# A change to a kernel

A Trainium2 kernel in raw Bass. Each change is traced through the code before it is run; then its result is given, and at the end why.

## The inputs

From the reference program:

~~~python
kernel_name = 'mk_hybrid_d2_jaxref_r8_120c12'
~~~

The reference program's inputs, by name, type and shape:

~~~text
L0_attn_a_x: float32 [16, 256, 128]
L0_attn_a_conv1_w: float32 [512, 1, 5]
L0_attn_a_conv1_b: float32 [512]
L0_attn_a_conv2_w: float32 [128, 4, 5]
L0_attn_a_conv2_b: float32 [128]
L0_attn_a_ln0_g: float32 [128]
L0_attn_a_ln0_b: float32 [128]
L0_attn_a_Wq: float32 [4, 128, 128]
L0_attn_a_bq: float32 [4, 128]
L0_attn_a_Wk: float32 [4, 128, 128]
L0_attn_a_bk: float32 [4, 128]
L0_attn_a_Wv: float32 [4, 128, 128]
L0_attn_a_bv: float32 [4, 128]
L0_attn_a_lnA_g: float32 [4, 128]
L0_attn_a_lnA_b: float32 [4, 128]
L0_attn_a_W1: float32 [128, 512]
L0_attn_a_b1: float32 [512]
L0_attn_a_W2: float32 [512, 128]
L0_attn_a_b2: float32 [128]
L0_attn_a_ln2_g: float32 [128]
L0_attn_a_ln2_b: float32 [128]
L0_attn_b_w_qkv: float32 [384, 128]
L0_attn_b_w_proj: float32 [128, 128]
L0_ffn_router_w: float32 [8, 128]
L0_ffn_router_b: float32 [8]
L0_ffn_expert_w: float32 [8, 128, 128]
L0_ffn_expert_b: float32 [8, 128]
L1_attn_a_Wqkv: float32 [128, 384]
L1_attn_a_bqkv: float32 [384]
L1_attn_a_Wo: float32 [128, 128]
L1_attn_a_bo: float32 [128]
L1_attn_b_Wqkv: float32 [384, 128]
L1_attn_b_bqkv: float32 [384]
L1_attn_b_Wo: float32 [128, 128]
L1_attn_b_bo: float32 [128]
L1_attn_b_wq: float32 [8]
L1_attn_b_wk: float32 [8]
L1_ffn_gamma: float32 [128]
L1_ffn_beta: float32 [128]
L1_ffn_Wr: float32 [128, 8]
L1_ffn_br: float32 [8]
L1_ffn_W1: float32 [8, 128, 512]
L1_ffn_b1: float32 [8, 512]
L1_ffn_W2: float32 [8, 512, 128]
L1_ffn_b2: float32 [8, 128]
~~~

## The kernel

This version passes the check below. Parts that the changes do not touch are left out, as marked.

~~~python
from collections import namedtuple
from contextlib import ExitStack
import numpy as np
import concourse.bass as bass
from concourse import mybir
F32 = mybir.dt.float32
BF16 = mybir.dt.bfloat16
U32 = mybir.dt.uint32
I32 = mybir.dt.int32
ALU = mybir.AluOpType
ACT = mybir.ActivationFunctionType
AX = mybir.AxisListType
P = 128
# ... lines 14 to 16 left out
C = 128
NH = 16
HD = C // NH
# ... lines 20 to 25 left out
FJ = FF // P
E = 8
# ... lines 28 to 32 left out
HALF = B * NT // PARTS
SLOTS = 2 * P
# ... lines 35 to 38 left out
GR = 4
GROUPS = HALF // GR
def semaphores(nc, ctx, prefix, names):
    sems = {n: nc.alloc_semaphore(f"{prefix}_{n}") for n in names.split()}
    def clear():
        nc.clear_and_free_semaphores(list(sems.values()))
        nc.all_engine_barrier()
    ctx.callback(clear)
    return sems
def finished(eng, sem, n):
    if isinstance(n, int) and n < 0:
        return
    eng.wait_ge(sem, n + 1)
# ... lines 52 to 56 left out
def turn(nc, out, in_, ident):
    return nc.tensor.matmul(out, lhsT=in_, rhs=ident, start=True, stop=True, is_transpose=True)
def spread(ap, n):
    return ap.unsqueeze(len(ap.shape)).broadcast_to([*ap.shape, n])
# ... lines 61 to 63 left out
    U = 2
    steps = B // U
    M2 = N // 2
# ... lines 67 to 74 left out
    RING = 3
# ... lines 76 to 78 left out
        def sb(name, shape, dt=F32):
            return ctx.enter_context(nc.sbuf_tensor("cv_" + name, shape, dt))
# ... lines 81 to 83 left out
        w1 = sb("w1", [P, NG, P])
        v2 = sb("v2", [P, NG * 3 * NT])
        m2 = sb("m2", [P, GC])
        w2 = sb("w2", [P, NG, 3, RW])
# ... lines 88 to 103 left out
        HT, ident, PS = g["HT"], g["ident"], g["PS"]
        shelf = [nc.dram_tensor(f"turned{k}", (C, NT * SPAN), F32, kind="Internal").ap() for k in range(2)]
        kept = [t.rearrange("(g c) (t x) -> c g t x", c=GC, t=NT) for t in shelf]
        block = ctx.enter_context(nc.Block())
# ... lines 108 to 120 left out
        def _(sp):
            xd = g["x_dram"].rearrange("b (m p) c -> m b p c", p=NT)
            sp.dma_start(xp[:, 0:2 * U], xd[:, 0:2 * U]).then_inc(s["x_first"], 16)
            for dst, src in g["first_loads"]:
                sp.dma_start(dst, src).then_inc(s["w"], 16)
            for dst, src in weights:
                sp.dma_start(dst, src).then_inc(s["w"], 16)
            for q in range(1, 4):
                sp.dma_start(xp[:, 4 * q:4 * q + 4], xd[:, 4 * q:4 * q + 4]).then_inc(s["x_rest"], 16)
            for i in range(steps):
                sp.wait_ge(s["rT"], i + 1)
                if i >= 2:
                    sp.wait_ge(s[f"im{(i - 2) % RING}"], 16 * SH * ((i - 2) // RING + 1))
                sp.dma_start(shelf[i % 2], rT[:, i % 2].rearrange("c t x -> c (t x)")).then_inc(s["kept"], 16)
                sp.wait_ge(s["kept"], 16 * (i + 1))
                if i >= RING:
                    sp.wait_ge(s["cy"], SETS * (i - RING + 1))
                for k in range(SH):
                    at, par = divmod(k, NT)
                    sp.dma_start(im[GC * k:GC * (k + 1), i % RING, :, 0:SPAN - 2],
                                 kept[i % 2][:, :, par, at:at + SPAN - 2]).then_inc(s[f"im{i % RING}"], 16)
                if i == 1:
                    for dst, src in g["loads"]:
                        sp.dma_start(dst, src).then_inc(s["later"], 16)
            sp.wait_ge(s["later"], 16 * len(g["loads"]))
# ... lines 146 to 357 left out
def linear_phase(nc, g):
    U = 4
    K = B * L
    with ExitStack() as ctx:
        s = semaphores(nc, ctx, "la", "zero pkv pq kv q k qs ks kcs ksum kmean km kvm kvbd kv2 kv2s den dens z qc qsn out yz y "
                                      "stats mv ve nm rstd shift un unt h blank late rows")
        def sb(name, shape, dt=F32):
            return ctx.enter_context(nc.sbuf_tensor("la_" + name, shape, dt))
# ... lines 366 to 391 left out
        HT, ident, PS = g["HT"], g["ident"], g["PS"]
        A = [PS[:, 2 * u, :] for u in range(U)]
        D = [PS[:, 2 * u + 1, :] for u in range(U)]
        block = ctx.enter_context(nc.Block())
# ... lines 396 to 404 left out
        def _(sp):
            xd = g["x_dram"].rearrange("b (h p) c -> p b h c", p=P)
            sp.dma_start(g["X"][:, :, :, :], xd).then_inc(s["late"], 16)
            for dst, src in g["late_loads"]:
                sp.dma_start(dst, src).then_inc(s["late"], 16)
            sp.wait_ge(s["blank"], 1)
            for u in range(PARTS):
                rows = g["xs"][u].rearrange("(k p f) c -> k p (f c)", p=P, f=SLOTS // P)
                for k in range(TILES):
                    sp.dma_start(rows[k], blank[:, :]).then_inc(s["rows"], 16)
            sp.wait_ge(s["late"], 16 * (len(g["late_loads"]) + 1))
            sp.wait_ge(s["rows"], 16 * PARTS * TILES)
# ... lines 417 to 641 left out
def ffn_phase(nc, g):
    U = 2
    steps = B // U
    with ExitStack() as ctx:
        s = semaphores(nc, ctx, "ff", "zero fixed tick atick h0 up gl down y yt stats mv vareps rstd un ug ub x")
        def sb(name, shape, dt=F32):
            return ctx.enter_context(nc.sbuf_tensor("ff_" + name, shape, dt))
# ... lines 649 to 658 left out
        X, HT, ident, PS = g["X"], g["HT"], g["ident"], g["PS"]
# ... lines 660 to 666 left out
        block = ctx.enter_context(nc.Block())
# ... lines 668 to 676 left out
        def _(pool):
            pool.memset(half[:, :, :], -0.5).then_inc(s["zero"], 1)
            pool.memset(eps[:, :, :], LN_EPS_A).then_inc(s["zero"], 1)
            pool.wait_ge(s["zero"], 2)
            pool.memset(g["parts"][:, :, :, :, :, :], 0.0).then_inc(s["fixed"], 1)
            pool.memset(g["va"][:, :, :, :, HD:], 1.0).then_inc(s["fixed"], 1)
            pool.wait_ge(s["fixed"], 2)
            pool.memset(g["parts"][:, :, :, 1, :, 3 * HD:3 * HD + 2], 1.0).then_inc(s["fixed"], 1)
            def step(i, par, next1, next2):
                pool.wait_ge(s["mv"], i + 1)
                pool.tensor_tensor(ve[:, :, :], mv[:, :, :, 1], eps[:, :, :], ALU.add).then_inc(s["vareps"], 1)
                pool.wait_ge(s["vareps"], i + 1)
                pool.tensor_tensor(rstd[:, :, :], ve[:, :, :], half[:, :, :], ALU.pow).then_inc(s["rstd"], 1)
                all_un = un[:, :, :, :].rearrange("p u h c -> p (u h) c")
                pool.wait_ge(s["un"], i + 1)
                pool.tensor_tensor(all_un, all_un, gain, ALU.mult).then_inc(s["ug"], 1)
            rounds(pool, step)
# ... lines 694 to 723 left out
        def _(pe):
            def first(i, par, u):
                pe.wait_ge(s["h0"], i * U + u + 1)
                finished(pe, s["gl"], (i - 1) * U + u)
                for j in range(FJ):
                    last = pe.matmul(up[u][:, j, :], lhsT=g["W1"][:, j * P:(j + 1) * P], rhs=h[:, par, u, :],
                                     start=True, stop=True)
                last.then_inc(s["up"], 1)
            def second(i, par, u):
                pe.wait_ge(s["gl"], i * U + u + 1)
                for j in range(FJ):
                    last = pe.matmul(D[u][:, 0:N], lhsT=g["W2"][:, j, :], rhs=gl[:, par, u, j, :],
                                     start=(j == 0), stop=(j == FJ - 1))
                last.then_inc(s["down"], 1)
            def step(i, par, next1, next2):
                for u in range(U):
                    if next1:
                        first(i + 1, 1 - par, u)
                    second(i, par, u)
                finished(pe, s["un"], i - 1)
                for u in range(U):
                    pe.wait_ge(s["y"], i * U + u + 1)
                    for t in range(NT):
                        last = turn(nc, T[u][:, t * P:(t + 1) * P], y[:, u, t * P:(t + 1) * P], ident[:, :])
                    last.then_inc(s["yt"], 1)
            for u in range(U):
                first(0, 0, u)
            rounds(pe, step)
        @block.scalar
        def _(act):
            act.preload_act_table_set("gelu_and_others")
            act.activation(g["identb"][:, :], ident[:, :], ACT.Copy)
            act.activation(g["trib"][:, :], g["tri"][:, 0, 0:P], ACT.Copy)
            def load(i, par):
                held(act, s["y"], (i - 1) * U - 1, s["atick"])
                for u in range(U):
                    act.activation(h[:, par, u, :], hv[:, i, u, :], ACT.Copy).then_inc(s["h0"], 1)
            def hidden(i, par):
                for u in range(U):
                    act.wait_ge(s["up"], i * U + u + 1)
                    for j in range(FJ):
                        last = act.activation(gl[:, par, u, j, :], up[u][:, j, :], ACT.Gelu, bias=g["b1"][:, j:j + 1])
                    last.then_inc(s["gl"], 1)
            def step(i, par, next1, next2):
                if next1:
                    hidden(i + 1, 1 - par)
                if next2:
                    load(i + 2, par)
            load(0, 0)
            load(1, 1)
            hidden(0, 0)
            rounds(act, step)
def moe0_phase(nc, g, name):
    U = 2
    steps = B // U
    EB = E // 2
# ... lines 780 to 782 left out
    with ExitStack() as ctx:
        s = semaphores(nc, ctx, name, "zero tick stats mv vareps rstd nm shift r rt rT lg lgb mx d eq rank best hot sum ex w ws wst "
                                      "wsT bias bx acc all side ptick part added")
        def sb(nm, shape, dt=F32):
            return ctx.enter_context(nc.sbuf_tensor(name + nm, shape, dt))
# ... lines 788 to 805 left out
        X, ident, PS = g["X"], g["ident"], g["PS"]
# ... lines 807 to 811 left out
        block = ctx.enter_context(nc.Block())
# ... lines 813 to 896 left out
                v.tensor_tensor(ht, ht, first, ALU.mult).then_inc(s["rank"], 1)
                beside(10)
                v.wait_ge(s["rank"], i + 1)
                v.tensor_reduce(mt, ht, AX.X, ALU.max).then_inc(s["best"], 1)
# ... lines 901 to 910 left out
                v.tensor_tensor(ht, ht, spread(wt, E), ALU.mult).then_inc(s["ws"], 1)
# ... lines 912 to 1007 left out
        def _(act):
            def prepare_r(i):
                finished(act, s["rt"], i - 1)
                act.wait_ge(s["shift"], i + 1)
                for u in range(U):
                    for h in range(NT):
                        last = act.activation(r[:, u, h, :], xv[:, i, u, h, :], ACT.Identity, bias=shift[:, u, h:h + 1],
                                              scale=rstd[:, u, h:h + 1])
# ... lines 1016 to 1036 left out
            def weigh(i, par, h):
                for u in range(U):
                    act.wait_ge(s["all"], ((i * NT + h) * 2 + 1) * U + u + 1)
                    for e in range(EB):
                        act.activation(side[:, par, e, u, h, :], Y[u][:, 1, e * C:(e + 1) * C], ACT.Copy,
                                       scale=hot[:, par, u, h, EB + e:EB + e + 1]).then_inc(s["side"], 1)
            def step(i, par, ahead):
                act.wait_ge(s["ws"], i + 1)
# ... lines 1045 to 1050 left out
                if ahead:
                    prepare_wsT(i + 1)
# ... lines 1053 to 1062 stand in the diff
    KEYED = 3 * HD
    ROWS = KEYED + (2 if keep_max else 0)
    HN = NH // 2
    PAIRS = NH // 2
    normed = norm_eps is not None
    if keep_max:
        AHEAD0, AHEAD1, AHEAD2 = 4, 3, 2
        NSB, EXPS = 3, 1
# ... lines 1071 to 1082 left out
    else:
        AHEAD0, AHEAD1, AHEAD2 = 3, 2, 1
        NSB, EXPS = 4, 2
# ... lines 1086 to 1098 left out
    with ExitStack() as ctx:
# ... lines 1100 to 1106 stand in the diff
        eps = sb("eps", [P, NT])
# ... lines 1108 to 1133 left out
        X, ident, PS = g["X"], g["ident"], g["PS"]
        parts, va, identb, trib = g["parts"], g["va"], g["identb"], g["trib"]
        wqkv, wo = g[name + "_wqkv"], g[name + "_wo"]
        SB = [PS[:, i, :] for i in range(NSB)]
        if keep_max:
            MB = PS[:, 3:5, :]
            OB, M0, M1 = PS[:, 5, :], PS[:, 6, :], PS[:, 7, :]
            bank_qkv, bank_k, bank_q = (M1, M0), M1, M0
# ... lines 1142 to 1147 stand in the diff
        def lane(h):
            return RW * (h % S)
# ... lines 1150 to 1159 stand in the diff
                pool.tensor_tensor(ve[:, :], mv[:, :, 1], eps[:, :], ALU.add).then_inc(s["vareps"], 1)
# ... lines 1161 to 1302 left out
        def _(v):
# ... lines 1304 to 1462 left out
            def route_step(b, h):
# ... lines 1464 to 1473 left out
                if b == LAST_UNIT + 1:
                    if h == 13:
                        route.count(v, 0)
                    if h == 15:
# ... lines 1478 to 1488 stand in the diff
                    take_q(0)
# ... lines 1490 to 1496 left out
                if b == 1 and not keep_max:
# ... lines 1498 to 1503 stand in the diff
                    if j == 0:
# ... lines 1505 to 1521 left out
        def _(pe):
# ... lines 1523 to 1566 left out
            def scores(b, j):
# ... lines 1568 to 1573 left out
                for t in range(NT):
                    lo = t * P if causal else 0
                    at = N if t else 0
                    for h in (2 * j, 2 * j + 1):
# ... lines 1578 to 1581 left out
                        if t == NT - 1:
# ... lines 1583 to 1588 stand in the diff
                    pe.wait_ge(s["oT0"], b + 1)
# ... lines 1590 to 1686 left out
            def step_plain(b):
                for h in range(NH):
# ... lines 1689 to 1722 left out
                    if h == AT["proj"] and b:
# ... lines 1724 to 1729 stand in the diff
                prepare_qkv(0, 1)
# ... lines 1731 to 1752 left out
            else:
# ... lines 1754 to 1763 stand in the diff
                prepare_qkv(1, 1)
# ... lines 1765 to 1772 left out
        def _(act):
# ... lines 1774 to 1792 left out
            def exps(b, h):
                act.wait_ge(s["sc"], b * NH + h + EXPS)
                finished(act, s["pv"], (b * NH + h - RING) // S * S + S - 1)
                if EXPS == 1:
                    act.activation(prob[:, h % RING, 0:n_prob], SB[(b * NH + h) % NSB][:, 0:n_prob], ACT.Exp,
                                   scale=scale).then_inc(s["exp"], 1)
# ... lines 1799 to 1860 left out
                prepare_rT(1)
# ... lines 1862 to 1870 stand in the diff
        return ctx.enter_context(nc.sbuf_tensor(name + nm, shape, dt))
    half = sb("half", [P, GR])
    plus = sb("plus", [P, GR])
    minus = sb("minus", [P, GR])
    eps = sb("eps", [P, GR])
# ... lines 1876 to 1888 left out
    nT = sb("nT", [P, 2, GR * P])
    lg = sb("lg", [P, HALF, E])
# ... lines 1891 to 1897 stand in the diff
    ca = sb("ca", [P, 8 + HALF, E], BF16)
    cb = sb("cb", [P, 8 + HALF, E], BF16)
    gt = sb("gt", [P, E, MOST])
# ... lines 1901 to 1906 left out
    pf = sb("pf", [P, 2, HALF])
# ... lines 1908 to 1920 stand in the diff
    def clear(pool):
# ... lines 1922 to 1926 left out
        for t in (ab, ca, cb):
# ... lines 1928 to 1936 stand in the diff
    def stats(v, i):
        for t in range(i * GR, (i + 1) * GR):
            last = v.bn_stats(st[:, t // HALF, t % HALF, :], xg[:, t, :])
        last.then_inc(s["stats"], 1)
    def aggr(v, i):
        v.wait_ge(s["stats"], i + 1)
# ... lines 1943 to 1945 left out
    def root(pool, i, step):
# ... lines 1947 to 1970 left out
    def scaled(act, i, side):
        u, _ = part(i)
# ... lines 1973 to 1980 left out
        u, _ = part(i)
# ... lines 1982 to 2011 left out
    def choose(v, u, part):
# ... lines 2013 to 2027 left out
        if part == 2:
            v.wait_ge(s["q2"], u + 1)
            finished(v, s["p1"], u - 1)
            v.tensor_tensor(h1[:, :, :], pr[:, :, :], spread(s1[:, u, :], E), ALU.is_equal).then_inc(s["eq"], 1)
            v.wait_ge(s["eq"], u + 1)
            v.tensor_tensor(h1[:, :, :], h1[:, :, :], first, ALU.mult).then_inc(s["rank1"], 1)
            v.wait_ge(s["rank1"], u + 1)
            v.tensor_reduce(mx[:, :], h1[:, :, :], AX.X, ALU.max).then_inc(s["best"], 1)
            v.wait_ge(s["best"], u + 1)
# ... lines 2037 to 2049 stand in the diff
            v.tensor_reduce(mx[:, :], h2[:, :, :], AX.X, ALU.max).then_inc(s["best2"], 1)
            v.wait_ge(s["best2"], u + 1)
            v.tensor_tensor(h2[:, :, :], h2[:, :, :], spread(mx[:, :], E), ALU.is_equal).then_inc(s["hot2"], 1)
            v.wait_ge(s["hot2"], u + 1)
            finished(v, s["rank"], u - 1)
# ... lines 2055 to 2061 stand in the diff
        v.wait_ge(s["zero"], 9)
        v.tensor_tensor(ca[:, 8:, :], ab[:, 8:, :], ab[:, 7:7 + HALF, :], ALU.add).then_inc(s["c1"], 1)
        v.wait_ge(s["c1"], u + 1)
        v.tensor_tensor(cb[:, 8:, :], ca[:, 8:, :], ca[:, 6:6 + HALF, :], ALU.add).then_inc(s["c2"], 1)
        v.wait_ge(s["c2"], u + 1)
# ... lines 2067 to 2073 stand in the diff
        pe.wait_ge(s["c8"], u + 1)
        finished(pe, s["rb"], u - 1)
        pe.matmul(M[:, 0:HALF * E], lhsT=trinb[:, :], rhs=ab[:, 8:, :].rearrange("p t e -> p (t e)"),
                  start=True, stop=False)
        pe.matmul(M[:, 0:HALF * E], lhsT=onesb[:, :], rhs=cb[:, 8:, :].rearrange("p t e -> p (t e)"),
                  start=False, stop=True)
        pe.matmul(M[:, HALF * E:HALF * E + E], lhsT=onesb[:, :], rhs=cb[:, 7 + HALF, :],
                  start=True, stop=True).then_inc(s["rank"], 1)
    def place(v, u, part, M):
        rank = M[:, 0:HALF * E].rearrange("p (t e) -> p t e", e=E)
        total = M[:, HALF * E:HALF * E + E]
        many = g["many"][:, :].unsqueeze(1).broadcast_to([P, E, MOST])
# ... lines 2086 to 2088 left out
            v.tensor_tensor(gt[:, :, :], spread(total, MOST), many, ALU.is_gt).then_inc(s["gt"], 1)
            v.wait_ge(s["gt"], u + 1)
            finished(v, s["base"], u - 1)
            v.tensor_reduce(na[:, 8:], gt[:, :, :], AX.X, ALU.add).then_inc(s["many"], 1)
            v.wait_ge(s["many"], u + 1)
            v.tensor_tensor(nb[:, 8:], na[:, 8:], na[:, 7:7 + E], ALU.add).then_inc(s["e1"], 1)
# ... lines 2095 to 2106 left out
        if part == 1:
# ... lines 2108 to 2113 left out
            v.tensor_scalar(te[:, u, :], tef[:, :], float(E - 1), None, ALU.min).then_inc(s["te"], 1)
            v.wait_ge(s["f2"], u + 1)
            v.tensor_reduce(pf[:, 1, :], t2[:, :, :], AX.X, ALU.add).then_inc(s["p2"], 1)
            v.wait_ge(s["f1"], u + 1)
            v.tensor_reduce(pf[:, 0, :], h1[:, :, :], AX.X, ALU.add).then_inc(s["p1"], 1)
            v.wait_ge(s["p2"], u + 1)
            v.wait_ge(s["p1"], u + 1)
            v.tensor_copy(pos[:, u], pf[:, :, :]).then_inc(s["pos"], 1)
    def scatter(pool, u, t, k):
        if t == 0 and k == 0:
            pool.wait_ge(s["pos"], u + 1)
# ... lines 2125 to 2158 stand in the diff
        yt_rows = [rows.rearrange("(i h p) c -> p i h c", h=T2, p=P) for rows in ys]
        XT = PS[:, 0, :]
        UP = [[PS[:, 1 + 2 * k + j, :] for j in range(2)] for k in range(2)]
        DN = PS[:, 5, :]
        M, M2 = PS[:, 6, :], PS[:, 7, :]
# ... lines 2164 to 2171 stand in the diff
                u, i = divmod(q, TILES)
                if i == 0:
                    sp.wait_ge(o["te"], u + 1)
# ... lines 2175 to 2180 stand in the diff
                finished(sp, s["xt"], q - RING)
                sp.dma_start(xin[:, q % RING], xt_rows[u][:, i]).then_inc(s[f"x{q % RING}"], 16)
            def store(q):
                sp.wait_ge(s["y"], q + 1)
                sp.dma_start(yt_rows[q // TILES][:, q % TILES], yo[:, q % RING]).then_inc(s[f"y{q % RING}"], 16)
# ... lines 2186 to 2200 left out
        def _(pool):
            def gather(u):
                for k in range(RING):
                    pool.wait_ge(s[f"y{k}"], 16 * (((u + 1) * TILES - 1 - k) // RING + 1))
                for t in range(HALF):
                    finished(pool, s["cm"], u * HALF + t - GY)
                    for k in range(2):
                        pool.indirect_dma_start(gy[:, (u * HALF + t) % GY, k, :], None, ys[u],
                                                bass.IndirectOffsetOnAxis(ap=pos[:, u, k, t:t + 1], axis=0))\
                            .then_inc(s[f"g{(u * HALF + t) % GY}"], 16)
            for i in range(GROUPS, 2 * GROUPS):
                for step in range(3):
                    route.root(pool, i, step)
            for at in range(2 * HALF):
                pool.wait_ge(s["down"], 8 + at // 3)
                route.scatter(pool, 1, at // 2, at % 2)
            gather(0)
            if out is not None:
# ... lines 2219 to 2233 stand in the diff
                for j in range(HJ, FJ):
# ... lines 2235 to 2243 stand in the diff
                v.wait_ge(s["cm1"], u * HALF + t + 1)
                v.scalar_tensor_tensor(out=x, in0=gy[:, (u * HALF + t) % GY, 1, :], scalar=s2[:, u, t:t + 1], in1=x,
                                       op0=ALU.mult, op1=ALU.add).then_inc(s["cm"], 1)
            def aside(q):
                if 1 <= q <= GROUPS:
# ... lines 2249 to 2260 left out
                    route.count(v, 1)
# ... lines 2262 to 2289 stand in the diff
            if out is not None:
                for t in range(HALF):
# ... lines 2292 to 2314 stand in the diff
                for h in range(T2):
                    last = turn(nc, XT[:, h * P:(h + 1) * P], xin[:, q % RING, h, :], ident[:, :])
# ... lines 2317 to 2323 stand in the diff
                        at = (k * HJ + j) * P
                        last = pe.matmul(UP[q % 2][k][:, j * SLOTS:(j + 1) * SLOTS], lhsT=wr[:, q % RING, at:at + P],
                                         rhs=xT[:, q % 2, :], start=True, stop=True)
                    last.then_inc(s[("up0", "up1")[k]], 1)
            def down(q):
                finished(pe, s["y"], q - 1)
                pe.wait_ge(s["ra"], q + 1)
                pe.wait_ge(s["rv"], q + 1)
                for h in range(T2):
                    for j in range(FJ):
                        at = FF + FJ + j * C
                        last = pe.matmul(DN[:, h * C:(h + 1) * C], lhsT=hid[:, q % 2, j, h * P:(h + 1) * P],
                                         rhs=wr[:, q % RING, at:at + C], start=(j == 0), stop=(j == FJ - 1))
                last.then_inc(s["down"], 1)
            def aside(q):
# ... lines 2339 to 2363 stand in the diff
            for q in range(Q):
# ... lines 2365 to 2368 left out
                down(q)
                aside(q)
# ... lines 2371 to 2380 stand in the diff
                act.activation(xT[:, q % 2, :], XT[:, 0:SLOTS], ACT.Identity, bias=g["beta"][:, 0:1],
                               scale=g["gamma"][:, 0:1]).then_inc(s["xT"], 1)
            def relu(q):
                act.wait_ge(s["up0"], q + 1)
                finished(act, s["down"], q - 2)
                for j in range(HJ):
# ... lines 2387 to 2398 stand in the diff
                        route.scaled(act, GROUPS + 2 + q, side)
                if q < GROUPS:
# ... lines 2401 to 2409 stand in the diff
                    route.scaled(act, i, side)
            relu(0)
            take_in(1)
            for q in range(Q):
                if q + 1 < Q:
# ... lines 2415 to 2421 stand in the diff
        def sb(name, shape, dt=F32):
            return ctx.enter_context(nc.sbuf_tensor(name, shape, dt))
        g = {"x_dram": d["x"]}
        g["X"] = sb("X", [P, B, NT, C])
        g["HT"] = sb("HT", [P, B, N])
        g["PS"] = ctx.enter_context(nc.psum_tensor("PS", [P, 8, 512], F32))
# ... lines 2428 to 2430 left out
        g["trib"] = sb("trib", [P, P], BF16)
# ... lines 2432 to 2438 stand in the diff
        def const(name, shape, when="loads"):
            g[name] = sb("k_" + name, shape)
            full = g[name][tuple(slice(None) for _ in shape)]
            g[when].append((full, d[name]))
        const("ident", [P, P], "first_loads")
# ... lines 2444 to 2447 left out
        conv_phase(nc, g)
# ... lines 2449 to 2464 stand in the diff
            sparse_phase(nc, g, "m1b", route, out)
# ... lines 2466 to 2479 left out
def tables():
# ... lines 2481 to 2499 left out
    t["many"] = np.tile(np.arange(MOST, dtype=np.float32) * SLOTS, (P, 1))
# ... lines 2501 to 2505 left out
    w1 = w1.reshape(ng, gc, MULT, TAPS)
# ... lines 2507 to 2511 left out
    w2 = w2.reshape(ng, gc, MULT, TAPS)
# ... lines 2513 to 2578 left out
~~~

## The check

Each version is built for the chip and then run in the instruction-level simulator with its race detector on. The run must end, and the outputs must be finite and agree with the reference within bounds. A version can fail by a data race, a semaphore race, a deadlock, NaN or inf, wrong values, a read of memory that it has not written, or a refusal by the build. The simulator fills memory that was never written with NaN and refuses most reads of bytes that still belong to an earlier tile.

## Change 1, to the kernel above

~~~diff
--- before.py
+++ after.py
@@ -1053,10 +1053,10 @@
                 if i + 2 < steps:
                     prepare_r(i + 2)
             rounds(prepare, step)
-Routing = namedtuple("Routing", "s rb1 ones8 ws s1 s2 pos te clear consts stats aggr root residual scaled turn_rows take_rows "
+Routing = namedtuple("Routing", "s s1 s2 pos te clear consts stats aggr root residual scaled turn_rows take_rows "
                                 "logits biased choose exps count ranks place scatter")
 def attention_phase(nc, g, name, scale=1.0, norm_eps=None, weights=False, bias=False, causal=False, keep_max=False,
-                    deflate=False, route=None, tail=False):
+                    deflate=False, route=None, tail=False, table=False):
     G = 4
     S = NH // G
     RING = 8
@@ -1100,7 +1100,8 @@
         s = semaphores(nc, ctx, name, "zero consts stats mv vareps rstd r rt rT qkv0 qkv1 raw0 raw sq ss sse ln root nwa "
                                       "nwb nwc rn unit wn hi lo kt qt kT qT top mx seg nhi0 nhi1 nlo0 nlo1 turn0 turn1 qh0 "
                                       "qh1 sc exp tri pv oT0 oT1 ot den y vsq vv vmax vinv yv dot dotv vd yd yt yT proj xb x"
-                                      + " tg0 tg1 tg2 tg3 tg4 tg5 tcm1 tcm" * tail)
+                                      + " tg0 tg1 tg2 tg3 tg4 tg5 tcm1 tcm" * tail
+                                      + " rb0 rb1 cps cs tps vconst vtab" * table)
         def sb(nm, shape, dt=F32):
             return ctx.enter_context(nc.sbuf_tensor(name + nm, shape, dt))
         half = sb("half", [P, NT])
@@ -1142,6 +1143,11 @@
         else:
             OB, M0, M1, M2 = PS[:, 4, :], PS[:, 5, :], PS[:, 6, :], PS[:, 7, :]
             bank_qkv, bank_k, bank_q = (M2, M2), M2, M1
+        if table:
+            rb1 = sb("rb1", [P, E, FJ, E])
+            ones8 = sb("ones8", [E, E])
+            cs = sb("cs", [E, C])
+            vconst = sb("vconst", [E, C])
         block = ctx.enter_context(nc.Block())
         def heads(ap):
             return ap.rearrange("p t (n d) -> p t n d", d=HD)
@@ -1150,10 +1156,19 @@
         def steps(step):
             for b in range(B):
                 step(b)
+        if table:
+            @block.sync
+            def _(sp):
+                sp.wait_ge(s["vconst"], 1)
+                sp.dma_start(g["vtab"], vconst[:, :].unsqueeze(1).broadcast_to([E, P, C])).then_inc(s["vtab"], 16)
+                sp.wait_ge(s["vtab"], 16)
         @block.gpsimd
         def _(pool):
             pool.memset(half[:, :], -0.5).then_inc(s["zero"], 1)
             pool.memset(eps[:, :], LN_EPS).then_inc(s["zero"], 1)
+            if table:
+                pool.memset(ones8[:, :], 1.0).then_inc(s["rb0"], 1)
+                pool.memset(rb1[:, :, :, :], 0.0).then_inc(s["rb0"], 1)
             pool.wait_ge(s["zero"], 2)
             def prepare_rstd(b):
                 pool.wait_ge(s["mv"], b + 1)
@@ -1478,11 +1493,26 @@
                         route.place(v, 0, 0, M1)
                 if b == LAST_UNIT + 2 and h == 8:
                     route.place(v, 0, 1, M1)
+            def bias_rows():
+                v.wait_ge(s["rb0"], 2)
+                for e in range(E):
+                    last = v.tensor_scalar(rb1[:, e, :, e], g["b1e"][:, e, :], 0.0, None, ALU.max)
+                last.then_inc(s["rb1"], 1)
+            def constant_rows():
+                v.wait_ge(s["cps"], 1)
+                v.tensor_tensor(cs[:, :], OB[0:E, 0:C], g["b2e"][:, :], ALU.add).then_inc(s["cs"], 1)
+                v.wait_ge(s["cs"], 1)
+                v.tensor_tensor(vconst[:, :], g["b2e"][:, :], cs[:, :], ALU.subtract).then_inc(s["cs"], 1)
+                v.wait_ge(s["cs"], 2)
+                v.wait_ge(s["tps"], 1)
+                v.tensor_tensor(vconst[:, :], vconst[:, :], OB[0:E, C:2 * C], ALU.add).then_inc(s["vconst"], 1)
             for b in range(2):
                 prepare_stats(b)
                 prepare_aggr(b)
                 if not keep_max:
                     prepare_r(b)
+            if table:
+                bias_rows()
             for b in range(2):
                 prepare_raw(b)
                 if keep_max and b == 1:
@@ -1498,6 +1528,8 @@
                     prepare_r(2)
                 if b == 0 and not keep_max:
                     take_q(0)
+                    if table:
+                        constant_rows()
             if keep_max:
                 for j in range(PAIRS):
                     prepare_max(0, j)
@@ -1583,6 +1615,8 @@
                             last.then_inc(s["sc"], 1)
             def products(b, gg):
                 if gg == 0:
+                    if table and b == 0:
+                        pe.wait_ge(s["vconst"], 1)
                     finished(pe, s["oT1"], b - 1)
                     pe.wait_ge(s["raw"], b + 1)
                 if gg == G // 2:
@@ -1724,6 +1758,18 @@
                         if b + AHEAD2 < B:
                             pe.wait_ge(s["qT"], b + AHEAD2 + 1)
                         complete_proj(b - 1)
+            def zero_rows(part):
+                if part == 0:
+                    pe.wait_ge(s["rb1"], 1)
+                    for e in range(E):
+                        for j in range(FJ):
+                            last = pe.matmul(OB[0:E, 0:C], lhsT=rb1[:, e, j, :], rhs=g["W2e"][:, e, j, :],
+                                             start=(e == 0 and j == 0), stop=(e == E - 1 and j == FJ - 1))
+                    last.then_inc(s["cps"], 1)
+                else:
+                    pe.wait_ge(s["cs"], 1)
+                    pe.matmul(OB[0:E, C:2 * C], lhsT=ones8[:, :], rhs=cs[:, :], start=True, stop=True)\
+                      .then_inc(s["tps"], 1)
             prepare_rt(0)
             if keep_max:
                 prepare_qkv(0, 0)
@@ -1754,10 +1800,14 @@
                 prepare_qkv(0, 0)
                 pe.wait_ge(s["raw0"], 1)
                 prepare_qkv(0, 1)
+                if table:
+                    zero_rows(0)
                 pe.wait_ge(s["raw"], 1)
                 turn_k(0)
                 turn_q(0)
                 prepare_rt(1)
+                if table:
+                    zero_rows(1)
                 pe.wait_ge(s["kT"], 1)
                 prepare_qkv(1, 0)
                 pe.wait_ge(s["raw0"], 2)
@@ -1862,9 +1912,9 @@
             steps(step)
             complete_oT(B - 1, 1)
             complete_yT(B - 1)
-def routing(nc, ctx, g, name, first_use=False):
+def routing(nc, ctx, g, name):
     s = semaphores(nc, ctx, name + "r", "zero stats mv vareps rstd v1 v2 v3 rstd2 v4 v5 v6 cols n xr nt nT lgm lgb mx d ex sum rsum p q2 eq "
-                                        "rank1 best hot1 rest mx2 eq2 rank2 best2 hot2 both ws c1 c2 c4 c8 rank gt many e1 "
+                                        "rank1 best hot1 rest mx2 eq2 rank2 best2 hot2 both c1 c2 c4 c8 rank gt many e1 "
                                         "e2 end base rb f1 p1 f2 p2 pos ge tef te sc0 sc1 consts")
     U = PARTS
     def sb(nm, shape, dt=F32):
@@ -1891,7 +1941,7 @@
     pr = sb("pr", [P, HALF, E])
     h1 = sb("h1", [P, HALF, E])
     h2 = sb("h2", [P, HALF, E])
-    ws = sb("ws", [P, U, HALF, E])
+    ws = sb("ws", [P, HALF, E])
     mx = sb("mx", [P, HALF])
     s1, s2, pos = g["s1"], g["s2"], g["pos"]
     ab = sb("ab", [P, 8 + HALF, E], BF16)
@@ -1908,13 +1958,11 @@
     ge = sb("ge", [P, TILES, E])
     tef = sb("tef", [P, TILES])
     te = sb("te", [P, U, TILES], I32)
-    rb1 = sb("rb1", [P, E, FJ, E]) if first_use else None
-    ones8 = sb("ones8", [E, E]) if first_use else None
     X, ident, xs = g["X"], g["ident"], g["xs"]
     xg = X[:, :, :, :].rearrange("p b h c -> p (b h) c")
     first = g["first"][:, :].unsqueeze(1).broadcast_to([P, HALF, E])
     bias = g["rb1"][:, :].unsqueeze(1).broadcast_to([P, GR, E])
-    ZEROED = 11 + 2 * first_use
+    ZEROED = 11
     def part(i):
         u, gi = divmod(i, GROUPS)
         return u, slice(gi * GR, (gi + 1) * GR)
@@ -1928,9 +1976,6 @@
             pool.memset(t[:, 0:8, :], 0.0).then_inc(s["zero"], 1)
         for t in (na, nb, nd):
             pool.memset(t[:, 0:8], 0.0).then_inc(s["zero"], 1)
-        if first_use:
-            pool.memset(ones8[:, :], 1.0).then_inc(s["zero"], 1)
-            pool.memset(rb1[:, :, :, :], 0.0).then_inc(s["zero"], 1)
         pool.wait_ge(s["zero"], ZEROED)
     def consts(act):
         act.activation(trinb[:, :], g["trin"][:, :], ACT.Copy).then_inc(s["consts"], 1)
@@ -2037,13 +2082,13 @@
             v.tensor_tensor(h1[:, :, :], h1[:, :, :], spread(mx[:, :], E), ALU.is_equal).then_inc(s["hot1"], 1)
         if part == 3:
             v.wait_ge(s["hot1"], u + 1)
-            v.scalar_tensor_tensor(out=ws[:, u], in0=h1[:, :, :], scalar=-2.0, in1=pr[:, :, :],
+            v.scalar_tensor_tensor(out=ws[:, :, :], in0=h1[:, :, :], scalar=-2.0, in1=pr[:, :, :],
                                    op0=ALU.mult, op1=ALU.add).then_inc(s["rest"], 1)
             v.wait_ge(s["rest"], u + 1)
-            v.tensor_reduce(s2[:, u, :], ws[:, u], AX.X, ALU.max).then_inc(s["mx2"], 1)
+            v.tensor_reduce(s2[:, u, :], ws[:, :, :], AX.X, ALU.max).then_inc(s["mx2"], 1)
             v.wait_ge(s["mx2"], u + 1)
             finished(v, s["f2"], u - 1)
-            v.tensor_tensor(h2[:, :, :], ws[:, u], spread(s2[:, u, :], E), ALU.is_equal).then_inc(s["eq2"], 1)
+            v.tensor_tensor(h2[:, :, :], ws[:, :, :], spread(s2[:, u, :], E), ALU.is_equal).then_inc(s["eq2"], 1)
             v.wait_ge(s["eq2"], u + 1)
             v.tensor_tensor(h2[:, :, :], h2[:, :, :], first, ALU.mult).then_inc(s["rank2"], 1)
             v.wait_ge(s["rank2"], u + 1)
@@ -2055,7 +2100,7 @@
             v.tensor_tensor(ab[:, 8:, :], h1[:, :, :], h2[:, :, :], ALU.add).then_inc(s["both"], 1)
     def exps(act, u):
         act.wait_ge(s["d"], u + 1)
-        finished(act, s["ws"], u - 1)
+        finished(act, s["rest"], u - 1)
         act.activation(pr[:, :, :], lg[:, :, :], ACT.Exp).then_inc(s["ex"], 1)
     def count(v, u):
         v.wait_ge(s["both"], u + 1)
@@ -2067,7 +2112,6 @@
         v.tensor_tensor(ca[:, 8:, :], cb[:, 8:, :], cb[:, 4:4 + HALF, :], ALU.add).then_inc(s["c4"], 1)
         v.wait_ge(s["c4"], u + 1)
         v.tensor_tensor(cb[:, 8:, :], ca[:, 8:, :], ca[:, 0:HALF, :], ALU.add).then_inc(s["c8"], 1)
-        v.tensor_tensor(ws[:, u], ab[:, 8:, :], pr[:, :, :], ALU.mult).then_inc(s["ws"], 1)
     def ranks(pe, u, M):
         pe.wait_ge(s["zero"], ZEROED)
         pe.wait_ge(s["consts"], 1)
@@ -2125,34 +2169,32 @@
             pool.wait_ge(s["n"], 2 * GROUPS * (u + 1))
         pool.indirect_dma_start(xs[u], bass.IndirectOffsetOnAxis(ap=pos[:, u, k, t:t + 1], axis=0),
                                 n[:, u, t, :], None).then_inc(s[f"sc{u}"], 16)
-    return Routing(s=s, rb1=rb1, ones8=ones8, ws=ws, s1=s1, s2=s2, pos=pos, te=te, clear=clear, consts=consts,
+    return Routing(s=s, s1=s1, s2=s2, pos=pos, te=te, clear=clear, consts=consts,
                    stats=stats, aggr=aggr, root=root, residual=residual, scaled=scaled, turn_rows=turn_rows,
                    take_rows=take_rows, logits=logits, biased=biased, choose=choose, exps=exps, count=count, ranks=ranks,
                    place=place, scatter=scatter)
-def sparse_phase(nc, g, name, route, out=None, first_use=False):
+def sparse_phase(nc, g, name, route, out=None):
     U = PARTS
     T2 = SLOTS // P
     Q = U * TILES
     RING = 4
     HJ = FJ // 2
-    INIT = (12, 17)
     COMBINE = TILES + 4
     with ExitStack() as ctx:
-        s = semaphores(nc, ctx, name, "rb1 cps cs tps vconst wst wT init xi w0 w1 w2 w3 x0 x1 x2 x3 xt xT up0 up1 ra rv "
+        s = semaphores(nc, ctx, name, "w0 w1 w2 w3 x0 x1 x2 x3 xt xT up0 up1 ra rv "
                                       "down y y0 y1 y2 y3 g0 g1 g2 g3 g4 g5 cm1 cm stored")
         o = route.s
         def sb(nm, shape, dt=F32):
             return ctx.enter_context(nc.sbuf_tensor(name + nm, shape, dt))
-        cs = sb("cs", [E, C]) if first_use else None
-        wT = sb("wT", [E, GR * P])
+        vr = sb("vr", [P, RING, C])
         wr = sb("wr", [P, RING, WROW])
         xin = sb("xin", [P, RING, T2, C])
         xT = sb("xT", [P, 2, SLOTS])
         hid = sb("hid", [P, 2, FJ, SLOTS])
         yo = sb("yo", [P, RING, T2, C])
         gy = g["gy"]
-        X, ident, PS, vconst = g["X"], g["ident"], g["PS"], g["vconst"]
-        rb1, ones8, ws, s1, s2, pos, te = (route.rb1, route.ones8, route.ws, route.s1, route.s2, route.pos, route.te)
+        X, ident, PS = g["X"], g["ident"], g["PS"]
+        s1, s2, pos, te = route.s1, route.s2, route.pos, route.te
         xg = X[:, :, :, :].rearrange("p b h c -> p (b h) c")
         xs, ys = g["xs"], g["ys"]
         xt_rows = [rows.rearrange("(i h p) c -> p i h c", h=T2, p=P) for rows in xs]
@@ -2164,8 +2206,6 @@
         block = ctx.enter_context(nc.Block())
         def tile_of(u, t):
             return xg[:, u * HALF + t, :]
-        def group_of(u, gi):
-            return xg[:, u * HALF + gi * GR:u * HALF + (gi + 1) * GR, :]
         @block.sync
         def _(sp):
             def load(q):
@@ -2175,6 +2215,9 @@
                 e = sp.value_load(te[0:1, u, i:i + 1], min_val=0, max_val=E - 1)
                 finished(sp, s["down"], q - RING)
                 sp.dma_start(wr[:, q % RING, :], g["wtab"][bass.ds(e, 1), :, :].rearrange("o p w -> p (o w)"))\
+                  .then_inc(s[f"w{q % RING}"], 16)
+                finished(sp, s["y"], q - RING)
+                sp.dma_start(vr[:, q % RING, :], g["vtab"][bass.ds(e, 1), :, :].rearrange("o p c -> p (o c)"))\
                   .then_inc(s[f"w{q % RING}"], 16)
                 if i == 0:
                     sp.wait_ge(o[f"sc{u}"], 16 * 2 * HALF)
@@ -2219,15 +2262,6 @@
                 gather(1)
         @block.vector
         def _(v):
-            def bias_rows():
-                for e in range(E):
-                    last = v.tensor_scalar(rb1[:, e, :, e], g["b1e"][:, e, :], 0.0, None, ALU.max)
-                last.then_inc(s["rb1"], 1)
-            def add_init(u, gi):
-                v.wait_ge(o["xr"], GROUPS * u + gi + 1)
-                v.wait_ge(s["init"], GROUPS * u + gi + 1)
-                x = group_of(u, gi)
-                v.tensor_tensor(x, x, M2.rearrange("p (t c) -> p t c", c=C), ALU.add).then_inc(s["xi"], 1)
             def relu(q):
                 v.wait_ge(s["up1"], q + 1)
                 finished(v, s["down"], q - 2)
@@ -2235,9 +2269,16 @@
                     last = v.tensor_scalar(hid[:, q % 2, j, :], UP[q % 2][1][:, (j - HJ) * SLOTS:(j - HJ + 1) * SLOTS],
                                            wr[:, q % RING, FF + j:FF + j + 1], 0.0, ALU.add, ALU.max)
                 last.then_inc(s["rv"], 1)
+            def take_out(q):
+                v.wait_ge(s["down"], q + 1)
+                v.wait_ge(s[f"w{q % RING}"], 32 * (q // RING + 1))
+                if q >= RING:
+                    v.wait_ge(s[f"y{q % RING}"], 16 * (q // RING))
+                v.tensor_tensor(yo[:, q % RING], DN[:, 0:T2 * C].rearrange("p (h c) -> p h c", h=T2),
+                                vr[:, q % RING, :].unsqueeze(1).broadcast_to([P, T2, C]), ALU.add).then_inc(s["y"], 1)
             def combine(u, t):
                 x = tile_of(u, t)
-                v.wait_ge(s["xi"], GROUPS * (u + 1))
+                v.wait_ge(o["xr"], GROUPS * (u + 1))
                 v.wait_ge(s[f"g{(u * HALF + t) % GY}"], 32 * ((u * HALF + t) // GY + 1))
                 v.scalar_tensor_tensor(out=x, in0=gy[:, (u * HALF + t) % GY, 0, :], scalar=s1[:, u, t:t + 1], in1=x,
                                        op0=ALU.mult, op1=ALU.add).then_inc(s["cm1"], 1)
@@ -2262,28 +2303,16 @@
                 if q == 9:
                     route.place(v, 1, 0, M)
                     route.place(v, 1, 1, M)
-                for u in range(U):
-                    if INIT[u] + 2 <= q < INIT[u] + 2 + GROUPS:
-                        add_init(u, q - INIT[u] - 2)
                 if COMBINE <= q < COMBINE + HALF:
                     combine(0, q - COMBINE)
-            if first_use:
-                bias_rows()
             for i in range(GROUPS, 2 * GROUPS):
                 route.stats(v, i)
                 route.aggr(v, i)
-            if first_use:
-                v.wait_ge(s["cps"], 1)
-                v.tensor_tensor(cs[:, :], M[0:E, 0:C], g["b2e"][:, :], ALU.add).then_inc(s["cs"], 1)
-                v.wait_ge(s["cs"], 1)
-                v.tensor_tensor(vconst[:, :], g["b2e"][:, :], cs[:, :], ALU.subtract).then_inc(s["cs"], 1)
-                v.wait_ge(s["cs"], 2)
-                v.wait_ge(s["tps"], 1)
-                v.tensor_tensor(vconst[:, :], vconst[:, :], M[0:E, C:2 * C], ALU.add).then_inc(s["vconst"], 1)
             relu(0)
             for q in range(Q):
                 if q + 1 < Q:
                     relu(q + 1)
+                take_out(q)
                 aside(q)
             for t in range(Q - COMBINE, HALF):
                 combine(0, t)
@@ -2292,23 +2321,6 @@
                     combine(1, t)
         @block.tensor
         def _(pe):
-            def turn_weights(u, gi):
-                if gi == 0:
-                    pe.wait_ge(o["rb"], U)
-                    pe.wait_ge(o["ws"], u + 1)
-                finished(pe, s["wT"], GROUPS * u + gi - 1)
-                for t in range(GR):
-                    last = turn(nc, M[0:E, t * P:(t + 1) * P], ws[:, u, gi * GR + t, :], ident[:, :])
-                last.then_inc(s["wst"], 1)
-            def init(u, gi):
-                if u == 0 and gi == 0:
-                    pe.wait_ge(o["lgb"], 2 * GROUPS)
-                pe.wait_ge(s["wT"], GROUPS * u + gi + 1)
-                finished(pe, s["xi"], GROUPS * u + gi - 1)
-                for t in range(GR):
-                    last = pe.matmul(M2[:, t * C:(t + 1) * C], lhsT=wT[:, t * P:(t + 1) * P], rhs=vconst[:, :],
-                                     start=True, stop=True)
-                last.then_inc(s["init"], 1)
             def turn_in(q):
                 pe.wait_ge(s[f"x{q % RING}"], 16 * (q // RING + 1))
                 finished(pe, s["xT"], q - 1)
@@ -2317,7 +2329,7 @@
                 last.then_inc(s["xt"], 1)
             def up(q):
                 pe.wait_ge(s["xT"], q + 1)
-                pe.wait_ge(s[f"w{q % RING}"], 16 * (q // RING + 1))
+                pe.wait_ge(s[f"w{q % RING}"], 32 * (q // RING + 1))
                 for k in range(2):
                     finished(pe, s[("ra", "rv")[k]], q - 2)
                     for j in range(HJ):
@@ -2339,25 +2351,9 @@
                 if 1 <= q <= GROUPS:
                     route.logits(pe, GROUPS + q - 1, M2)
                 if q < GROUPS:
-                    if q == 0 and first_use:
-                        pe.wait_ge(s["vconst"], 1)
                     route.turn_rows(pe, GROUPS + q, M)
                 if q == 8:
                     route.ranks(pe, 1, M)
-                for u in range(U):
-                    if INIT[u] <= q < INIT[u] + GROUPS:
-                        turn_weights(u, q - INIT[u])
-                    if INIT[u] + 1 <= q < INIT[u] + 1 + GROUPS:
-                        init(u, q - INIT[u] - 1)
-            if first_use:
-                pe.wait_ge(s["rb1"], 1)
-                for e in range(E):
-                    for j in range(FJ):
-                        last = pe.matmul(M[0:E, 0:C], lhsT=rb1[:, e, j, :], rhs=g["W2e"][:, e, j, :],
-                                         start=(e == 0 and j == 0), stop=(e == E - 1 and j == FJ - 1))
-                last.then_inc(s["cps"], 1)
-                pe.wait_ge(s["cs"], 1)
-                pe.matmul(M[0:E, C:2 * C], lhsT=ones8[:, :], rhs=cs[:, :], start=True, stop=True).then_inc(s["tps"], 1)
             turn_in(0)
             up(0)
             turn_in(1)
@@ -2371,10 +2367,6 @@
         @block.scalar
         def _(act):
             act.preload_act_table_set("exp_and_others")
-            def take_weights(u, gi):
-                act.wait_ge(s["wst"], GROUPS * u + gi + 1)
-                finished(act, s["init"], GROUPS * u + gi - 1)
-                act.activation(wT[:, :], M[0:E, :], ACT.Copy).then_inc(s["wT"], 1)
             def take_in(q):
                 act.wait_ge(s["xt"], q + 1)
                 finished(act, s["up1"], q - 2)
@@ -2387,12 +2379,6 @@
                     last = act.activation(hid[:, q % 2, j, :], UP[q % 2][0][:, j * SLOTS:(j + 1) * SLOTS], ACT.Relu,
                                           bias=wr[:, q % RING, FF + j:FF + j + 1])
                 last.then_inc(s["ra"], 1)
-            def take_out(q):
-                act.wait_ge(s["down"], q + 1)
-                if q >= RING:
-                    act.wait_ge(s[f"y{q % RING}"], 16 * (q // RING))
-                act.activation(yo[:, q % RING].rearrange("p h c -> p (h c)"), DN[:, 0:T2 * C], ACT.Copy)\
-                   .then_inc(s["y"], 1)
             def aside(q):
                 if q < 2:
                     for side in range(2):
@@ -2401,9 +2387,6 @@
                     route.take_rows(act, GROUPS + q, M)
                 if q == 5:
                     route.exps(act, 1)
-                for u in range(U):
-                    if INIT[u] <= q < INIT[u] + GROUPS:
-                        take_weights(u, q - INIT[u])
             take_in(0)
             for i in range(GROUPS, GROUPS + 2):
                 for side in range(2):
@@ -2415,7 +2398,6 @@
                     relu(q + 1)
                 if q + 2 < Q:
                     take_in(q + 2)
-                take_out(q)
                 aside(q)
 def build(nc, d, out):
     with ExitStack() as ctx:
@@ -2432,7 +2414,7 @@
         g["first_loads"], g["loads"], g["late_loads"] = [], [], []
         for n in CONV:
             g[n] = d[n]
-        g["vconst"] = sb("vconst", [E, C])
+        g["vtab"] = nc.dram_tensor("no_input_rows", (E, P, C), F32, kind="Internal").ap()
         g["wtab"] = d["wtab"]
         g["xs"] = [nc.dram_tensor(f"rows_in{u}", (ROWS, C), F32, kind="Internal").ap() for u in range(PARTS)]
         g["ys"] = [nc.dram_tensor(f"rows_out{u}", (ROWS, C), F32, kind="Internal").ap() for u in range(PARTS)]
@@ -2449,16 +2431,16 @@
         linear_phase(nc, g)
         ffn_phase(nc, g)
         moe0_phase(nc, g, "m0a")
-        attention_phase(nc, g, "a0", norm_eps=1.1920928955078125e-07, scale=HD ** -0.5, deflate=True)
+        attention_phase(nc, g, "a0", norm_eps=1.1920928955078125e-07, scale=HD ** -0.5, deflate=True, table=True)
         moe0_phase(nc, g, "m0b")
         g["s1"] = sb("s1", [P, PARTS, HALF])
         g["s2"] = sb("s2", [P, PARTS, HALF])
         g["pos"] = sb("pos", [P, PARTS, 2, HALF], U32)
         g["gy"] = sb("gy", [P, GY, 2, C])
         with ExitStack() as kept:
-            route = routing(nc, kept, g, "m1a", first_use=True)
+            route = routing(nc, kept, g, "m1a")
             attention_phase(nc, g, "a1", scale=HD ** -0.5, bias=True, causal=True, keep_max=True, route=route)
-            sparse_phase(nc, g, "m1a", route, first_use=True)
+            sparse_phase(nc, g, "m1a", route)
         with ExitStack() as kept:
             route = routing(nc, kept, g, "m1b")
             attention_phase(nc, g, "a2", norm_eps=1e-6, weights=True, bias=True, keep_max=True, route=route, tail=True)
~~~

### Trace

1. Hunks in order.
- `Routing` loses `rb1 ones8 ws`; `attention_phase` gains `table`.
- Seven semaphores are added under `table`: `rb0 rb1 cps cs tps vconst vtab`.
- Four SBUF tensors are added: `rb1`, `ones8`, `cs`, `vconst`.
- A sync body writes DRAM `vtab`; the pool gains two memsets on `rb0`.
- Vector gains `bias_rows` and `constant_rows`; PE gains `zero_rows(0)`, `zero_rows(1)` in OB (bank 4), and a `vconst` wait in `products`.
- `routing`: `ws` becomes one slot, the `ws` semaphore goes, `exps` waits on `rest`, ZEROED is 11.
- `sparse_phase`: the init path through M and M2 goes; `vr` ring added; two DMAs per `w` semaphore (counts of 32); `take_out` moves from ACT to Vector and adds `vr`; `combine` waits `xr`.
- `build`: `vtab` (E, P, C) replaces SBUF `vconst`; a0 gets `table=True`.

2. Are the a0 tensors written before use? Pool memsets `ones8` and all of `rb1`, each +1 on `rb0`. Vector does `v.wait_ge(s["rb0"], 2)`, then fills column e of slice e, with +1 on `rb1` at the last. PE waits `rb1` 1. `ones8` is read only after `cs` 1, which Vector raises after its `rb0` wait, so that read is ordered through Vector. The inputs `b1e`, `W2e`, `b2e` are constants; the printed load lists are waited in conv (`later`) and linear (`late`), both before a0. Which list names them is left out. The shapes agree with the removed code's use.

3. Does the small chain cycle? PE in the plain branch: `prepare_qkv(0, 1)`, `zero_rows(0)`, wait `raw` 1, `turn_k(0)`, `turn_q(0)`, `prepare_rt(1)`, `zero_rows(1)`, wait `kT` 1. Vector: `prepare_r` for 0 and 1, `bias_rows`, `prepare_raw(0)`, `take_q(0)`, `constant_rows`, then b = 1.
`zero_rows(0)` needs `rb1`, raised before Vector's first raw work, so PE never waits there on something behind itself. `constant_rows` needs `cps` (before `turn_q`), raises `cs` 1, then needs `tps`, for which PE needs only `cs` 1 and `prepare_rt(1)`. The r for unit 1 was issued by Vector earlier. Both chains advance; the bodies of `prepare_rt` and `take_q` are left out.

4. Can bank 4 collide? With keep_max false, SB is banks 0-3, OB 4, M0 to M2 are 5-7. PE writes columns 0:128, Vector reads after `cps`, PE writes 128:256 only after `cs` 1, which is the completion of that read. Vector's second operation touches SBUF alone. The last read follows `tps`. The next printed PE use of OB is `products`, holding on `vconst` 1 at b = 0, gg = 0. The Trainium skill's PSUM page says two engines in one bank and quadrant collide whatever the columns; these waits keep them apart. The first group opens with start on the first of its E*FJ matmuls; the second opens a new group only after the first has been read, so clearing the bank's bits costs nothing.

5. Semaphore `cs`: 1, then 2, the second issued after `v.wait_ge(s["cs"], 1)`; PE waits for 1 and needs only the first. `rb0` is waited at its total of 2. `vconst` is incremented once. No wait there has two possible sources.

6. Is the table DMA legal? Source: SBUF [8, 128], unsqueezed to [8, 128 at step 0, 128]. Partitions come from dim 0, and later dims step inside the row. The Trainium skill's DMA page lets a source repeat; the destination names each element once. There are 8 x 128 runs of 512 bytes, about 128 per engine, far below 65,535. Sync waits `vtab` 16, and the phase's exit has an all-engine barrier, so m1a and m1b read landed rows. Whether a second sync body exists in this function is not visible.

7. `load(q)`: `e` indexes wtab, then `finished(sp, s["y"], q - RING)`, then `g["vtab"][bass.ds(e, 1), :, :]` rearranged to [128, 128] into `vr[:, q % RING, :]`. Shape and form agree with wtab. At q = 0..3 the wait returns at once. At q = 4 it waits y 1, so `take_out(0)` has read slot 0.

8. Can w counts be met by the wrong increments? Slot 0: q = 0 brings 32, q = 4 brings 64. PE `up(0)` waits 32, that is, both DMAs. The q = 4 loads follow down 1, which follows `up(0)`, so w0 was already 32. `take_out(0)` waits down 1 and then w0 32; the first 32 must be both q = 0 transfers. No wait sits at 16 or 48. The warning about two in-flight DMAs sharing a count therefore finds no partial threshold.

9. Does moving `take_out` to Vector deadlock? Vector at q: `relu(q + 1)`, `take_out(q)`, `aside(q)`. PE `down(q)` needs ra and rv of q and y of q - 1, all earlier. `take_out(q)` needs down q + 1 and, from q = 4, the store of q - 4. If `aside(q)` waits on PE's `aside(q + 1)`, PE needs rv of q + 1 and y of q, both issued before `aside(q)`. Anything further ahead was already held by rv. Sync's new wait on y of q - 4 needs the store of q - 8; the sync loop is left out, but four ring slots place that store earlier. `combine(0, t)` starts at TILES + 4, after Vector has issued every unit-0 `take_out`, so `gather(0)` can fill. Closed.

10. `take_out` operands: DN as [128, 2, 128] in PSUM, vr [128, 128] broadcast to it, output yo in SBUF: one PSUM tensor input, fp32. PE reuses DN after `finished(pe, s["y"], q - 1)`, and y now comes from the reader. ACT no longer touches bank 5. yo reuse waits the store's 16 * (q // 4).

11. Routing buffers. `ws` single slot: unit 1's `rest` rewrites it; unit 0's readers, `mx2` and `eq2`, were each waited on Vector. `pr` for unit 1: `exps` waits `rest` 1; the printed later reader was the removed product in `count`, while the `eq` read in part 2 precedes through Vector's own waits. Safe. ZEROED drops by the two memsets removed.

12. Do values agree? Before: sum over chosen e of p_e * vconst_e, plus s1 and s2 times the gathered rows. Now each row holds DN + vconst_e, weighted by s1 and s2, which are the probabilities of the two chosen experts: s1 is matched with pr by equality, s2 is the max after masking the first. The sum is the same up to rounding. Tile expert `te` selects both tables. `combine` waits `xr` 4(u + 1), the full residual, so dropping `xi` leaves X ordered; M and M2 lose only waits belonging to the removed writers.

13. Space: sparse gains vr, 2 KiB, and drops wT, 2 KiB, with cs; a0 gains rb1 and about 1 KiB more, before gy is allocated. Small growth.

14. Weighing: no fault remains on the printed lines. The riskiest new access is Vector's read of `vr` in `take_out`, closed by `v.wait_ge(s[f"w{q % RING}"], 32 * (q // RING + 1))` with the reload behind y. Residual doubt lies in the unseen sync loop and the detector's view of w. The forecast is a pass.

Verdict before the run: it passes the check (chance of passing: 84 in 100).

### Result

The version passed the check.

## Why change 1 passed

A near version failed with a data race:

~~~text
PsumBankConflict: PSUM bank conflict (core 0): DVE READ(PS) and the earlier PE WRITE(PS) both use PSUM bank 5, partitions 0-31, and nothing orders them: the earlier instruction is PE instruction #6440 and engine DVE is only synchronized with PE instructions through #6426.
Prior Instruction I-22808 :  PE Matmult out=[dt.float32@PS_set+2816:[[4096, 128], [1, 128]]] in=[dt.float32@m1awr_set+1928:[[4112, 128], [1, 128]], dt.float32@m1ahid_set+1792:[[2048, 128], [1, 128]]] start_tensor_calc=False stop_tensor_calc=True tile_size=(128, 128) tile_position=(0, 0) 
[cut]
~~~

From that version to this one:

~~~diff
--- before.py
+++ after.py
@@ -2202,5 +2202,5 @@
         XT = PS[:, 0, :]
         UP = [[PS[:, 1 + 2 * k + j, :] for j in range(2)] for k in range(2)]
-        DN = [PS[:, 5, k * SLOTS:(k + 1) * SLOTS] for k in range(2)]
+        DN = PS[:, 5, :]
         M, M2 = PS[:, 6, :], PS[:, 7, :]
         block = ctx.enter_context(nc.Block())
@@ -2275,5 +2275,5 @@
                 if q >= RING:
                     v.wait_ge(s[f"y{q % RING}"], 16 * (q // RING))
-                v.tensor_tensor(yo[:, q % RING], DN[q % 2].rearrange("p (h c) -> p h c", h=T2),
+                v.tensor_tensor(yo[:, q % RING], DN[:, 0:T2 * C].rearrange("p (h c) -> p h c", h=T2),
                                 vr[:, q % RING, :].unsqueeze(1).broadcast_to([P, T2, C]), ALU.add).then_inc(s["y"], 1)
             def combine(u, t):
@@ -2339,5 +2339,5 @@
                     last.then_inc(s[("up0", "up1")[k]], 1)
             def down(q):
-                finished(pe, s["y"], q - 2)
+                finished(pe, s["y"], q - 1)
                 pe.wait_ge(s["ra"], q + 1)
                 pe.wait_ge(s["rv"], q + 1)
@@ -2345,5 +2345,5 @@
                     for j in range(FJ):
                         at = FF + FJ + j * C
-                        last = pe.matmul(DN[q % 2][:, h * C:(h + 1) * C], lhsT=hid[:, q % 2, j, h * P:(h + 1) * P],
+                        last = pe.matmul(DN[:, h * C:(h + 1) * C], lhsT=hid[:, q % 2, j, h * P:(h + 1) * P],
                                          rhs=wr[:, q % RING, at:at + C], start=(j == 0), stop=(j == FJ - 1))
                 last.then_inc(s["down"], 1)
~~~

The place most easily broken is PSUM bank 5. `take_out` now runs on Vector and reads DN there, while PE writes the next tile's product into it. `down(q)` opens with `finished(pe, s["y"], q - 1)`, a wait for y to reach q. `take_out(q - 1)` raises y on completion, so its read is over before PE writes. In the other direction `v.wait_ge(s["down"], q + 1)` holds Vector until the last matmul of tile q.

The near version shows what the first wait prevents. It split DN into two 256-column halves and waited only for `q - 2`, as if halves were independent. Both halves lie in bank 5. The message's PE write is at 2816 = 5*512 + 256, the upper half; `hid` offset 1792 and `wr` offset 1928 give an odd tile, j = 3, h = 0. The Vector read, whose own instruction line is cut from the message, is likely `take_out` of the tile before, in the lower half.

The deciding rule, in the PSUM skill page and the message alike, is that two engines conflict by bank and quadrant, not by column. The passing version has one DN and the `q - 1` wait. Both results come from the simulator; neither shows a chip run.

The trace in hindsight. The forecast was right. Step 10 decided it: "PE reuses DN after `finished(pe, s["y"], q - 1)`, and y now comes from the reader". The near version's message bears on exactly that wait. Step 4 had already stated the column-independent bank rule, for bank 4. Step 14 named the `vr` read as the riskiest access; the near run points to bank 5.



Steps 3 and 9 rested partly on left-out lines: the bodies of `prepare_rt` and `take_q`, and the sync loop in `sparse_phase`. Step 2 left open which load lists hold `b1e`, `W2e` and `b2e`. The pass settles, for the simulator, the doubts about the sync loop, a second sync body and the detector's view of w.

To carry over. When a PSUM read moves to another engine or a PSUM tile is split for double buffering, check that a completion wait separates writer and reader per bank and quadrant; disjoint columns of one bank do not.
